# A change to a kernel

A Trainium2 kernel in Tile. Each change is traced through the code before it is run; then its result is given, and at the end why.

## The reference

~~~python
import numpy as np
import jax
import jax.numpy as jnp
def _softmax(x, axis=-1):
    return jax.nn.softmax(x, axis=axis)
def _gelu(x):
    return jax.nn.gelu(x, approximate=True)
def _silu(x):
    return jax.nn.silu(x)
def _sigmoid(x):
    return jax.nn.sigmoid(x)
def _layernorm(x, axis=-1, eps=1e-05):
    m = jnp.mean(x, axis=axis, keepdims=True)
    v = jnp.var(x, axis=axis, keepdims=True)
    return (x - m) / jnp.sqrt(v + eps)
def _scatter_add(tgt, idx, src, axis=0):
    return tgt.at[idx].add(src)
def _segment_sum(src, seg, n):
    return jax.ops.segment_sum(src, seg, n)
kernel_name = 'mk_adaln_d1_jaxref_r4_e0b12a'
def setup_inputs(seed: int=0):
    np.random.seed(seed)
    _w = jnp.asarray
    def _L0_attn_setup():
        import jax, jax.numpy as jnp
        import numpy as np
        key = jax.random.key(seed)
        k1, k2, k3 = jax.random.split(key, 3)
        N, S, D = (8, 512, 256)
        x = jax.random.normal(k1, (N, S, D), dtype=jnp.float32)
        std = np.sqrt(2.0 / D).astype(np.float32)
        w_lhs = jax.random.normal(k2, (1, 1, D), dtype=jnp.float32) * std
        w_rhs = jax.random.normal(k3, (1, 1, D), dtype=jnp.float32) * std
        return {'x': x, 'w_lhs': w_lhs, 'w_rhs': w_rhs}
    _L0_attn_in = _L0_attn_setup()
    def _L0_ffn_setup():
        import jax, jax.numpy as jnp
        import numpy as np
        HIDDEN = 256
        INTER = 1024
        key = jax.random.key(seed)
        k1, k2, k3, k4, k5 = jax.random.split(key, 5)
        hidden_states = jax.random.normal(k1, (4, 512, HIDDEN), dtype=jnp.float32)
        W1 = jax.random.normal(k2, (HIDDEN, INTER), dtype=jnp.float32) * (1.0 / np.sqrt(HIDDEN))
        b1 = jax.random.normal(k3, (INTER,), dtype=jnp.float32) * 0.02
        W2 = jax.random.normal(k4, (INTER, HIDDEN), dtype=jnp.float32) * (1.0 / np.sqrt(INTER))
        b2 = jax.random.normal(k5, (HIDDEN,), dtype=jnp.float32) * 0.02
        return {'hidden_states': hidden_states, 'W1': W1, 'b1': b1, 'W2': W2, 'b2': b2}
    _L0_ffn_in = _L0_ffn_setup()
    _L0_c = _w((lambda *s: np.random.randn(*s).astype(np.float32) * 0.05)(8, 256))
    _L0_wmod = _w((lambda *s: np.random.randn(*s).astype(np.float32) * 0.05)(256, 6 * 256) * 256 ** (-0.5))
    _d = {'L0_attn_x': _L0_attn_in['x'], 'L0_attn_w_lhs': _L0_attn_in['w_lhs'], 'L0_attn_w_rhs': _L0_attn_in['w_rhs'], 'L0_ffn_W1': _L0_ffn_in['W1'], 'L0_ffn_b1': _L0_ffn_in['b1'], 'L0_ffn_W2': _L0_ffn_in['W2'], 'L0_ffn_b2': _L0_ffn_in['b2'], 'L0_c': _L0_c, 'L0_wmod': _L0_wmod}
    _x0 = _d['L0_attn_x']
    _d['L0_attn_x'] = jax.random.normal(jax.random.fold_in(jax.random.key(seed), 1), (8, 1024, 256), dtype=_x0.dtype)
    del _x0
    return _d
def reference(L0_attn_x, L0_attn_w_lhs, L0_attn_w_rhs, L0_ffn_W1, L0_ffn_b1, L0_ffn_W2, L0_ffn_b2, L0_c, L0_wmod):
    def _L0_attn_ref(x, w_lhs, w_rhs):
        import jax, jax.numpy as jnp
        import numpy as np
        lhs = x * w_lhs
        rhs = x * w_rhs
        scores = jnp.einsum('nsd,ntd->nst', lhs, rhs)
        attn = jax.nn.softmax(scores, axis=2)
        return jnp.einsum('nst,ntd->nsd', attn, x)
    def _L0_ffn_ref(hidden_states, W1, b1, W2, b2):
        import jax, jax.numpy as jnp
        import numpy as np
        HIDDEN = 256
        INTER = 1024
        h = jax.nn.relu(jnp.einsum('bsh,hi->bsi', hidden_states, W1) + b1)
        return jnp.einsum('bsi,ih->bsh', h, W2) + b2
    x = L0_attn_x
    mod = (_silu(L0_c) @ L0_wmod).reshape(L0_c.shape[0], 6, 1, -1)
    sa, ca, ga, sb, cb, gb = (mod[:, 0], mod[:, 1], mod[:, 2], mod[:, 3], mod[:, 4], mod[:, 5])
    ga = (2 * (ga >= 0) - 1) * jnp.maximum(jnp.abs(ga), 0.25)
    gb = (2 * (gb >= 0) - 1) * jnp.maximum(jnp.abs(gb), 0.25)
    h = _layernorm(x, axis=-1) * (1 + ca) + sa
    x = x + ga * _L0_attn_ref(h, L0_attn_w_lhs, L0_attn_w_rhs)
    h = _layernorm(x, axis=-1) * (1 + cb) + sb
    x = x + gb * _L0_ffn_ref(h, L0_ffn_W1, L0_ffn_b1, L0_ffn_W2, L0_ffn_b2)
    return x
_drawn_inputs = setup_inputs
def setup_inputs(seed=0):
    import zlib
    import numpy as np
    out = dict(_drawn_inputs(seed))
    spreads = {}
    factors = {'L0_attn_w_lhs': 8.0, 'L0_attn_w_rhs': 8.0, 'L0_ffn_b1': 8.0, 'L0_ffn_b2': 8.0}
    for name, (base, spread) in spreads.items():
        noise = np.random.default_rng([zlib.crc32(name.encode()), seed]).standard_normal(out[name].shape)
        drawn = base * np.exp(spread * noise) if base else spread * noise
        out[name] = jnp.asarray(drawn.astype(out[name].dtype))
    for name, factor in factors.items():
        out[name] = (out[name] * factor).astype(out[name].dtype)
    return out
~~~

## The kernel

This version passes the check below.

~~~python
from contextlib import ExitStack
import concourse.bass as bass
import concourse.tile as tile
from concourse import bass_isa, mybir
from concourse.bass import ds, ts
from concourse.masks import make_identity
from concourse._compat import with_exitstack
F32 = mybir.dt.float32
F32R = mybir.dt.float32r
AF = mybir.ActivationFunctionType
ALU = mybir.AluOpType
PSUM = bass.MemoryType.PSUM
P = 128
EPS = 1e-5
GATE_MIN = 0.25
@with_exitstack
def adaln_block_kernel(
    ctx: ExitStack,
    tc: tile.TileContext,
    x: bass.AP,
    w_lhs: bass.AP,
    w_rhs: bass.AP,
    W1: bass.AP,
    b1: bass.AP,
    W2: bass.AP,
    b2: bass.AP,
    c: bass.AP,
    wmod: bass.AP,
    out: bass.AP,
):
    nc = tc.nc
    B, S, D = x.shape
    INTER = W1.shape[1]
    ND = D // P
    NI = INTER // P
    H = 512
    NH = S // H
    TH = H // P
    NT = S // P
    G = B * NH
    HW = D + 2
    const = ctx.enter_context(tc.tile_pool(name="const", bufs=1))
    sb = ctx.enter_context(tc.tile_pool(name="sb", bufs=2))
    ps = ctx.enter_context(tc.tile_pool(name="ps", bufs=2, space=PSUM))
    dram = ctx.enter_context(tc.tile_pool(name="dram", bufs=1, space=bass.MemoryType.DRAM))
    def bank(tag, name, bufs):
        return ps.tile([P, H], F32, tag=tag, name=name, bufs=bufs)
    def acc_bank(name):
        return bank("acc", name, 4)
    def tr_bank(name):
        return bank("tr", name, 2)
    def s_tile(name):
        return sb.tile([P, H], F32, tag="s", name=name, bufs=12)
    def row_tile(name):
        return sb.tile([P, D], F32, tag="row", name=name, bufs=4)
    c_sb = row_tile("c_sb")[:B]
    nc.sync.dma_start(out=c_sb, in_=c)
    NV = NI + 2 * ND
    vecs = const.tile([NV, P], F32, name="vecs")
    nc.scalar.dma_start(out=vecs[0:NI, :], in_=b1.rearrange("(k p) -> k p", p=P))
    nc.scalar.dma_start(
        out=vecs[NI : NI + ND, :], in_=w_lhs.rearrange("a b (k p) -> (a b k) p", p=P)
    )
    nc.scalar.dma_start(
        out=vecs[NI + ND : NV, :], in_=w_rhs.rearrange("a b (k p) -> (a b k) p", p=P)
    )
    wm = {}
    def load_wm(n, eng):
        for k in range(ND):
            wm[k, n] = s_tile(f"wm_{k}_{n}")
            eng.dma_start(out=wm[k, n], in_=wmod[ts(k, P), ts(n, H)])
    load_wm(0, nc.sync)
    xl_t = {}
    def load_x(b, g):
        t = sb.tile([P, TH, D], F32, tag="xl", name=f"xl_{b}_{g}", bufs=2)
        nc.sync.dma_start(
            out=t, in_=x[b, ds(g * H, H), :].rearrange("(t p) d -> p t d", p=P)
        )
        xl_t[b, g] = t
    load_x(0, 0)
    load_x(0, 1)
    load_wm(1, nc.scalar)
    load_wm(2, nc.scalar)
    b2_row = const.tile([P, D], F32, name="b2_row")
    nc.scalar.dma_start(out=b2_row, in_=b2.partition_broadcast(P))
    ident = const.tile([P, P], F32, name="ident")
    make_identity(nc, ident)
    neghalf = const.tile([P, TH], F32, name="neghalf")
    nc.gpsimd.memset(neghalf, -0.5)
    den = row_tile("den")[:B]
    nc.scalar.activation(den, c_sb, AF.Exp, scale=-1.0)
    nc.vector.tensor_scalar(den, den, 1.0, None, ALU.add)
    nc.vector.reciprocal(den, den)
    nc.vector.tensor_tensor(den, c_sb, den, ALU.mult)
    pt = tr_bank("pt_c")
    for k in range(ND):
        nc.tensor.transpose(pt[:, ts(k, B)], den[:, ts(k, P)], ident[:B, :B])
    nc.tensor.transpose(pt[:, ds(ND * B, NV)], vecs, ident[:NV, :NV])
    scT = const.tile([P, ND, B], F32, name="scT")
    nc.vector.tensor_copy(scT.rearrange("p k b -> p (k b)"), pt[:, : ND * B])
    cols = const.tile([P, NV], F32, name="cols")
    nc.vector.tensor_copy(cols, pt[:, ds(ND * B, NV)])
    b1_col = lambda i: cols[:, i : i + 1]
    wl_col = lambda k: cols[:, NI + k : NI + k + 1]
    wr_col = lambda k: cols[:, NI + ND + k : NI + ND + k + 1]
    rows_d = dram.tile([6, B, D], F32, name="rows_d")
    def modulation(n):
        pm = acc_bank(f"pm_{n}")
        for k in range(ND):
            nc.tensor.matmul(
                pm[:B, :], lhsT=scT[:, k, :], rhs=wm[k, n], start=(k == 0), stop=(k == ND - 1)
            )
        m = s_tile(f"mod_{n}").rearrange("p (s d) -> p s d", d=D)[:B]
        nc.vector.tensor_copy(m.rearrange("b s d -> b (s d)"), pm[:B, :])
        for j in range(2):
            s, v = 2 * n + j, m[:, j, :]
            if s in (1, 4):
                nc.vector.tensor_scalar(v, v, 1.0, None, ALU.add)
            if s in (2, 5):
                sign = row_tile(f"sign_{s}")[:B]
                neg = row_tile(f"neg_{s}")[:B]
                nc.vector.tensor_scalar(sign, v, 0.0, 2.0, ALU.is_ge, ALU.mult)
                nc.vector.tensor_scalar(sign, sign, -1.0, None, ALU.add)
                nc.vector.tensor_scalar(neg, v, -1.0, None, ALU.mult)
                nc.vector.tensor_tensor(v, v, neg, ALU.max)
                nc.vector.tensor_scalar(v, v, GATE_MIN, None, ALU.max)
                nc.vector.tensor_tensor(v, v, sign, ALU.mult)
            nc.sync.dma_start(out=rows_d[s], in_=v)
    rows_t = {}
    def load_rows(b, which):
        for s in which:
            t = sb.tile([P, D], F32, tag=f"r{s}", name=f"r{s}_{b}", bufs=1 if s < 2 else 2)
            nc.sync.dma_start(out=t, in_=rows_d[s, b : b + 1].partition_broadcast(P))
            rows_t[b, s] = t
    w1h = const.tile([P, ND, INTER], F32R, name="w1h")
    w1l = const.tile([P, ND, INTER], F32R, name="w1l")
    w2h = const.tile([P, NI, D], F32R, name="w2h")
    w2l = const.tile([P, NI, D], F32R, name="w2l")
    def split(hi, lo, src, eng):
        if eng is nc.scalar:
            nc.scalar.copy(hi, src)
        else:
            nc.vector.tensor_copy(hi, src)
        nc.vector.tensor_tensor(lo, src, hi.bitcast(F32), ALU.subtract)
    def load_w1(k, j):
        t = s_tile(f"w1s_{k}_{j}")
        nc.sync.dma_start(out=t, in_=W1[ts(k, P), ts(j, H)])
        split(w1h[:, k, ts(j, H)], w1l[:, k, ts(j, H)], t, nc.scalar)
    def load_w2(j):
        t = s_tile(f"w2s_{j}")
        nc.sync.dma_start(
            out=t.rearrange("p (i d) -> p i d", d=D),
            in_=W2[ds(j * 2 * P, 2 * P), :].rearrange("(i p) d -> p i d", p=P),
        )
        sl = lambda w: w[:, ts(j, 2), :].rearrange("p i d -> p (i d)")
        split(sl(w2h), sl(w2l), t, nc.scalar)
    def norm_stats(mv, src, name):
        st = sb.tile([P, nc.vector.BN_STATS_DIM], F32, tag="st", name=f"st_{name}", bufs=4)
        nc.vector.bn_stats(st, src)
        nc.vector.bn_aggr(mv, st)
    def rstd_of(r, var, n):
        nc.vector.tensor_scalar(r, var, EPS, None, ALU.add)
        nc.gpsimd.tensor_tensor(r, r, neghalf[:, :n], ALU.pow)
    hh = [const.tile([P, HW], F32R, name=f"hh_{t}") for t in range(NT)]
    hl = [const.tile([P, D], F32R, name=f"hl_{t}") for t in range(NT)]
    for t in range(NT):
        nc.gpsimd.memset(hh[t][:, D:HW].bitcast(F32), 1.0)
    h_t, T_t = {}, {}
    def ln1(b, g):
        xl = xl_t[b, g]
        mv = sb.tile([P, TH, 2], F32, tag="mva", name=f"mva_{b}_{g}")
        r = sb.tile([P, TH], F32, tag="ra", name=f"ra_{b}_{g}")
        for t in range(TH):
            norm_stats(mv[:, t, :], xl[:, t, :], f"a{b}_{g}_{t}")
        rstd_of(r, mv[:, :, 1], TH)
        h = sb.tile([P, TH, D], F32, tag="h", name=f"h_{b}_{g}", bufs=2)
        h_t[b, g] = h
        for t in range(TH):
            nc.vector.tensor_scalar(
                h[:, t, :], xl[:, t, :], mv[:, t, 0:1], r[:, t : t + 1],
                ALU.subtract, ALU.mult,
            )
        for t in range(0, TH, 2):
            hp = h[:, t : t + 2, :]
            for s, op in ((1, ALU.mult), (0, ALU.add)):
                row = rows_t[b, s].unsqueeze(1).broadcast_to([P, 2, D])
                nc.gpsimd.tensor_tensor(hp, hp, row, op)
    def transpose_h(b, g, k):
        h = h_t[b, g]
        if k == 0:
            for n in ("lh", "ll", "rh", "rl"):
                T_t[n, b, g] = sb.tile(
                    [P, ND, H], F32R, tag=f"{n}{g}", name=f"{n}_{b}_{g}", bufs=1
                )
        pt = tr_bank(f"pth_{b}_{g}_{k}")
        for t in range(TH):
            nc.tensor.transpose(pt[:, ts(t, P)], h[:, t, ts(k, P)], ident)
        for n, w in (("l", wl_col(k)), ("r", wr_col(k))):
            hi, lo = T_t[n + "h", b, g][:, k, :], T_t[n + "l", b, g][:, k, :]
            nc.scalar.activation(hi, pt, AF.Copy, scale=w)
            nc.vector.scalar_tensor_tensor(
                lo, pt, w, hi.bitcast(F32), ALU.mult, ALU.subtract
            )
    def split_h(b, t):
        src = h_t[b, t // TH][:, t % TH, :]
        split(hh[t][:, :D], hl[t], src, nc.scalar)
    S_t, M_t = {}, {}
    def put(b, g, j, c0, src):
        n = src.shape[1]
        if (b, g, j) not in S_t:
            S_t[b, g, j] = s_tile(f"s_{b}_{g}_{j}")
        nc.scalar.copy(S_t[b, g, j][:, ds(c0, n)], src)
        if (b, g) not in M_t:
            M_t[b, g] = sb.tile([P, H], F32, tag="m", name=f"m_{b}_{g}", bufs=2)
            assert n == H
            nc.vector.tensor_copy(M_t[b, g], src)
        else:
            m = M_t[b, g][:, ds(c0, n)]
            nc.vector.tensor_tensor(m, src, m, ALU.max)
    def score_rows(b, gt, i, gs, c0):
        pa = acc_bank(f"ps_{b}_{gt}_{i}_{gs}")
        o = pa[:, c0:H]
        n = 0
        for k in range(ND):
            for wn, mn in (("rh", "lh"), ("rh", "ll"), ("rl", "lh")):
                nc.tensor.matmul(
                    o,
                    lhsT=T_t[wn, b, gt][:, k, ts(i, P)],
                    rhs=T_t[mn, b, gs][:, k, c0:H],
                    start=(n == 0),
                    stop=(n == 3 * ND - 1),
                )
                n += 1
        return o
    def diagonal(b, g):
        base = g * TH
        for i in range(TH):
            c0 = min(i, TH - 2) * P
            put(b, g, base + i, c0, score_rows(b, g, i, g, c0))
        for i in range(1, TH):
            n = min(i, TH - 2)
            pt = tr_bank(f"pts_{b}_{g}_{i}")
            for q in range(n):
                nc.tensor.transpose(
                    pt[:, ts(q, P)], S_t[b, g, base + q][:, ts(i, P)], ident
                )
            put(b, g, base + i, 0, pt[:, : n * P])
    def scores(b, g):
        if g == 0:
            diagonal(b, 0)
            for i in range(TH):
                put(b, 0, TH + i, 0, score_rows(b, 1, i, 0, 0))
            for i in range(TH):
                pt = tr_bank(f"ptq_{b}_{i}")
                for q in range(TH):
                    nc.tensor.transpose(
                        pt[:, ts(q, P)], S_t[b, 0, TH + q][:, ts(i, P)], ident
                    )
                put(b, 1, i, 0, pt)
        else:
            diagonal(b, 1)
        mb = sb.tile([P, H], F32, tag="mb", name=f"mb_{b}_{g}", bufs=1)
        nc.gpsimd.partition_all_reduce(mb, M_t[b, g], P, bass_isa.ReduceOp.max)
        M_t[b, g, "all"] = mb
    P_t = {}
    def softmax_tile(b, g, j):
        s = S_t[b, g, j]
        nc.gpsimd.tensor_tensor(s, s, M_t[b, g, "all"], ALU.subtract)
        e = acc_bank(f"e_{b}_{g}_{j}")
        nc.scalar.activation(e, s, AF.Exp)
        ph = sb.tile([P, H], F32R, tag="ph", name=f"ph_{b}_{g}_{j}", bufs=NT)
        pl = sb.tile([P, H], F32R, tag="pl", name=f"pl_{b}_{g}_{j}", bufs=NT)
        split(ph, pl, e, nc.scalar)
        P_t[b, g, j] = (ph, pl)
    x2_t, xr_t, h2_t = {}, {}, {}
    def load_xr(b, g, i):
        t = sb.tile([P, D], F32, tag="xr", name=f"xr_{b}_{g}_{i}", bufs=3)
        nc.sync.dma_start(out=t, in_=x[b, ds((g * TH + i) * P, P), :])
        xr_t[b, g, i] = t
    def attend(b, g, i):
        po = acc_bank(f"po_{b}_{g}_{i}")
        for j in range(NT):
            ph, pl = P_t[b, g, j]
            for n, (w, m, wd) in enumerate(((ph, hh, HW), (ph, hl, D), (pl, hh, HW))):
                nc.tensor.matmul(
                    po[:, :wd],
                    lhsT=w[:, ts(i, P)],
                    rhs=m[j][:, :wd],
                    start=(j == 0 and n == 0),
                    stop=(j == NT - 1 and n == 2),
                )
        rl = sb.tile([P, 1], F32, tag="rl", name=f"rl_{b}_{g}_{i}", bufs=4)
        nc.vector.reciprocal(rl, po[:, D : D + 1])
        x2 = sb.tile([P, D], F32, tag="x2", name=f"x2_{b}_{g}_{i}", bufs=7)
        nc.vector.scalar_tensor_tensor(
            x2, po[:, :D], rl, rows_t[b, 2], ALU.mult, ALU.mult
        )
        nc.vector.tensor_tensor(x2, x2, xr_t[b, g, i], ALU.add)
        x2_t[b, g, i] = x2
    def ln2(b, g, i):
        if i == 0:
            h2_t[b, g] = tuple(
                sb.tile([P, ND, H], F32R, tag=f"h2{n}", name=f"h2{n}_{b}_{g}", bufs=1)
                for n in "hl"
            )
        x2 = x2_t[b, g, i]
        mv = sb.tile([P, 2], F32, tag="mvb", name=f"mvb_{b}_{g}_{i}", bufs=4)
        r = sb.tile([P, 1], F32, tag="rb", name=f"rb_{b}_{g}_{i}", bufs=4)
        norm_stats(mv, x2, f"b{b}_{g}_{i}")
        rstd_of(r, mv[:, 1:2], 1)
        xn = row_tile(f"xn_{b}_{g}_{i}")
        nc.vector.scalar_tensor_tensor(
            xn, x2, mv[:, 0:1], rows_t[b, 4], ALU.subtract, ALU.mult
        )
        nc.vector.scalar_tensor_tensor(xn, xn, r, rows_t[b, 3], ALU.mult, ALU.add)
        pt = tr_bank(f"ptx_{b}_{g}_{i}")[:, :D]
        for k in range(ND):
            nc.tensor.transpose(pt[:, ts(k, P)], xn[:, ts(k, P)], ident)
        hi, lo = (h2[:, :, ts(i, P)] for h2 in h2_t[b, g])
        split(hi, lo, pt.rearrange("p (k s) -> p k s", k=ND), nc.scalar)
    def ffn(b, g, hooks):
        hi, lo = h2_t[b, g]
        yb = [bank("y", f"py_{b}_{g}_{i}", 2) for i in range(TH // 2)]
        py = [yb[t // 2][:, ts(t % 2, D)] for t in range(TH)]
        f_t = {}
        def up(i):
            pf = acc_bank(f"pf_{b}_{g}_{i}")
            n = 0
            for k in range(ND):
                for w, m in ((w1h, hi), (w1h, lo), (w1l, hi)):
                    nc.tensor.matmul(
                        pf, lhsT=w[:, k, ts(i, P)], rhs=m[:, k, :],
                        start=(n == 0), stop=(n == 3 * ND - 1),
                    )
                    n += 1
            fh = sb.tile([P, H], F32R, tag="fh", name=f"fh_{b}_{g}_{i}", bufs=3)
            fl = sb.tile([P, H], F32R, tag="fl", name=f"fl_{b}_{g}_{i}", bufs=3)
            nc.scalar.activation(pf, pf, AF.Relu, bias=b1_col(i))
            split(fh, fl, pf, nc.scalar)
            f_t[i] = (fh, fl)
        def down(i):
            fh, fl = f_t[i]
            for t in range(TH):
                for n, (w, m) in enumerate(((fh, w2h), (fh, w2l), (fl, w2h))):
                    nc.tensor.matmul(
                        py[t], lhsT=w[:, ts(t, P)], rhs=m[:, i, :],
                        start=(i == 0 and n == 0 and t % 2 == 0),
                        stop=(i == NI - 1 and n == 2),
                        skip_group_check=True,
                    )
        LAG = 2
        for i in range(NI + LAG):
            if i < NI:
                up(i)
                for hook in hooks.get(i, ()):
                    hook()
            if i >= LAG:
                down(i - LAG)
        last = (b, g) == (B - 1, NH - 1)
        for t in range(TH):
            y = row_tile(f"y_{b}_{g}_{t}")
            x2 = x2_t[b, g, t]
            eng = nc.vector if last else nc.gpsimd
            nc.vector.tensor_tensor(y, py[t], b2_row, ALU.add)
            eng.tensor_tensor(y, y, rows_t[b, 5], ALU.mult)
            eng.tensor_tensor(x2, x2, y, ALU.add)
            nc.sync.dma_start(out=out[b, ds((g * TH + t) * P, P), :], in_=x2)
    modulation(0)
    load_rows(0, (0, 1))
    modulation(1)
    modulation(2)
    load_rows(0, (2, 3, 4, 5))
    for g in range(NH):
        ln1(0, g)
        for k in range(ND):
            transpose_h(0, g, k)
    for t in range(NT):
        split_h(0, t)
    for k in range(ND):
        for j in range(INTER // H):
            load_w1(k, j)
    for j in range(NI // 2):
        load_w2(j)
    scores(0, 0)
    for i in range(TH):
        load_xr(0, 0, i)
    for j in range(NT):
        softmax_tile(0, 0, j)
    for i in range(TH):
        attend(0, 0, i)
        ln2(0, 0, i)
    for q in range(G):
        b, g = divmod(q, NH)
        nxt = divmod(q + 1, NH) if q + 1 < G else None
        hooks = {i: [] for i in range(NI)}
        def at(i, f, *a):
            hooks[i].append(lambda: f(*a))
        if nxt:
            scores(*nxt)
            for i in range(TH):
                load_xr(*nxt, i)
            for j in range(NT):
                at(j, softmax_tile, *nxt, j)
        if g == 0 and b + 1 < B:
            load_x(b + 1, 0)
            load_x(b + 1, 1)
            load_rows(b + 1, (0, 1))
            at(1, ln1, b + 1, 0)
            at(4, transpose_h, b + 1, 0, 0)
            at(5, transpose_h, b + 1, 0, 1)
            at(4, ln1, b + 1, 1)
        if g == NH - 1 and b + 1 < B:
            load_rows(b + 1, (2, 3, 4, 5))
            for t in range(NT):
                at(t, split_h, b + 1, t)
        ffn(b, g, hooks)
        if nxt:
            for i in range(TH):
                attend(*nxt, i)
                ln2(*nxt, i)
                if g == 0 and b + 1 < B and i in (1, 2):
                    transpose_h(b + 1, 1, i - 1)
_INS = [
    "L0_attn_x",
    "L0_attn_w_lhs",
    "L0_attn_w_rhs",
    "L0_ffn_W1",
    "L0_ffn_b1",
    "L0_ffn_W2",
    "L0_ffn_b2",
    "L0_c",
    "L0_wmod",
]
def kernel(**inputs):
    import numpy as _np
    import concourse.bacc as _bacc
    import concourse.tile as _tile
    from concourse import mybir as _mybir
    from concourse.bass_utils import run_bass_kernel_spmd as _run
    nc = _bacc.Bacc("TRN2", target_bir_lowering=False, num_devices=1)
    arrays, args = {}, []
    for name in _INS:
        a = _np.ascontiguousarray(inputs[name])
        arrays[f"in_{name}_dram"] = a
        args.append(
            nc.dram_tensor(
                f"in_{name}_dram", a.shape, _mybir.dt.from_np(a.dtype), kind="ExternalInput"
            ).ap()
        )
    shape = tuple(inputs["L0_attn_x"].shape)
    args.append(nc.dram_tensor("out_0_dram", shape, F32, kind="ExternalOutput").ap())
    with _tile.TileContext(nc, schedule_with_timeline_sim=True) as tc:
        adaln_block_kernel(tc, *args)
    r = _run(nc, [arrays], core_ids=[0])
    return r.results[0]["out_0_dram"]
~~~

## The check

Each version is built for the chip and then run in the instruction-level simulator with its race detector on. The run must end, and the outputs must be finite and agree with the reference within bounds. A version can fail by a data race, a semaphore race, a deadlock, NaN or inf, wrong values, a read of memory that it has not written, or a refusal by the build. The simulator fills memory that was never written with NaN and refuses most reads of bytes that still belong to an earlier tile. Tile gives a tile its slot at its first write; tiles of one tag take their slots in the order in which the code first writes them, while other ready work may be reordered; a deadlock over slots is found when the kernel is built.

## Change 1, to the kernel above

~~~diff
--- before.py
+++ after.py
@@ -142,12 +142,14 @@
         else:
             nc.vector.tensor_copy(hi, src)
         nc.vector.tensor_tensor(lo, src, hi.bitcast(F32), ALU.subtract)
+    def stage(name):
+        return sb.tile([P, H], F32, tag="pl", name=name, bufs=NT)
     def load_w1(k, j):
-        t = s_tile(f"w1s_{k}_{j}")
+        t = stage(f"w1s_{k}_{j}")
         nc.sync.dma_start(out=t, in_=W1[ts(k, P), ts(j, H)])
         split(w1h[:, k, ts(j, H)], w1l[:, k, ts(j, H)], t, nc.scalar)
     def load_w2(j):
-        t = s_tile(f"w2s_{j}")
+        t = stage(f"w2s_{j}")
         nc.sync.dma_start(
             out=t.rearrange("p (i d) -> p i d", d=D),
             in_=W2[ds(j * 2 * P, 2 * P), :].rearrange("(i p) d -> p i d", p=P),
@@ -165,26 +167,28 @@
     hl = [const.tile([P, D], F32R, name=f"hl_{t}") for t in range(NT)]
     for t in range(NT):
         nc.gpsimd.memset(hh[t][:, D:HW].bitcast(F32), 1.0)
-    h_t, T_t = {}, {}
-    def ln1(b, g):
+    h_t, T_t, st_t = {}, {}, {}
+    def ln1_stats(b, g):
         xl = xl_t[b, g]
         mv = sb.tile([P, TH, 2], F32, tag="mva", name=f"mva_{b}_{g}")
         r = sb.tile([P, TH], F32, tag="ra", name=f"ra_{b}_{g}")
         for t in range(TH):
             norm_stats(mv[:, t, :], xl[:, t, :], f"a{b}_{g}_{t}")
         rstd_of(r, mv[:, :, 1], TH)
-        h = sb.tile([P, TH, D], F32, tag="h", name=f"h_{b}_{g}", bufs=2)
-        h_t[b, g] = h
-        for t in range(TH):
+        st_t[b, g] = (mv, r)
+        h_t[b, g] = sb.tile([P, TH, D], F32, tag="h", name=f"h_{b}_{g}", bufs=2)
+    def ln1_apply(b, g, j):
+        mv, r = st_t[b, g]
+        h = h_t[b, g]
+        for t in range(2 * j, 2 * j + 2):
             nc.vector.tensor_scalar(
-                h[:, t, :], xl[:, t, :], mv[:, t, 0:1], r[:, t : t + 1],
+                h[:, t, :], xl_t[b, g][:, t, :], mv[:, t, 0:1], r[:, t : t + 1],
                 ALU.subtract, ALU.mult,
             )
-        for t in range(0, TH, 2):
-            hp = h[:, t : t + 2, :]
-            for s, op in ((1, ALU.mult), (0, ALU.add)):
-                row = rows_t[b, s].unsqueeze(1).broadcast_to([P, 2, D])
-                nc.gpsimd.tensor_tensor(hp, hp, row, op)
+        hp = h[:, ds(2 * j, 2), :]
+        for s, op in ((1, ALU.mult), (0, ALU.add)):
+            row = rows_t[b, s].unsqueeze(1).broadcast_to([P, 2, D])
+            nc.gpsimd.tensor_tensor(hp, hp, row, op)
     def transpose_h(b, g, k):
         h = h_t[b, g]
         if k == 0:
@@ -232,42 +236,46 @@
                 )
                 n += 1
         return o
-    def diagonal(b, g):
+    def mirror(bank_of, name, src, c0, n, dst):
+        pt = bank_of(f"{name}_{c0}")
+        for q in range(n):
+            nc.tensor.transpose(pt[:, ts(q, P)], S_t[src[q]][:, ts(c0, P)], ident)
+        put(*dst, 0, pt[:, : n * P])
+    def scores(b, g):
         base = g * TH
+        steps = []
+        def direct(gt, i, c0):
+            put(b, g, gt * TH + i, c0, score_rows(b, gt, i, g, c0))
         for i in range(TH):
-            c0 = min(i, TH - 2) * P
-            put(b, g, base + i, c0, score_rows(b, g, i, g, c0))
+            steps.append(lambda i=i: direct(g, i, min(i, TH - 2) * P))
+        if g == 0:
+            for i in range(TH):
+                steps.append(lambda i=i: direct(1, i, 0))
         for i in range(1, TH):
-            n = min(i, TH - 2)
-            pt = tr_bank(f"pts_{b}_{g}_{i}")
-            for q in range(n):
-                nc.tensor.transpose(
-                    pt[:, ts(q, P)], S_t[b, g, base + q][:, ts(i, P)], ident
-                )
-            put(b, g, base + i, 0, pt[:, : n * P])
-    def scores(b, g):
+            src = [(b, g, base + q) for q in range(TH)]
+            steps.append(
+                lambda i=i: mirror(
+                    tr_bank, f"pts_{b}_{g}", src, i, min(i, TH - 2), (b, g, base + i)
+                )
+            )
         if g == 0:
-            diagonal(b, 0)
             for i in range(TH):
-                put(b, 0, TH + i, 0, score_rows(b, 1, i, 0, 0))
-            for i in range(TH):
-                pt = tr_bank(f"ptq_{b}_{i}")
-                for q in range(TH):
-                    nc.tensor.transpose(
-                        pt[:, ts(q, P)], S_t[b, 0, TH + q][:, ts(i, P)], ident
-                    )
-                put(b, 1, i, 0, pt)
-        else:
-            diagonal(b, 1)
+                src = [(b, 0, TH + q) for q in range(TH)]
+                steps.append(
+                    lambda i=i: mirror(acc_bank, f"ptq_{b}", src, i, TH, (b, 1, i))
+                )
+        return steps
+    def column_max(b, g):
         mb = sb.tile([P, H], F32, tag="mb", name=f"mb_{b}_{g}", bufs=1)
         nc.gpsimd.partition_all_reduce(mb, M_t[b, g], P, bass_isa.ReduceOp.max)
         M_t[b, g, "all"] = mb
     P_t = {}
-    def softmax_tile(b, g, j):
+    def shift(b, g, j):
         s = S_t[b, g, j]
         nc.gpsimd.tensor_tensor(s, s, M_t[b, g, "all"], ALU.subtract)
+    def expo(b, g, j):
         e = acc_bank(f"e_{b}_{g}_{j}")
-        nc.scalar.activation(e, s, AF.Exp)
+        nc.scalar.activation(e, S_t[b, g, j], AF.Exp)
         ph = sb.tile([P, H], F32R, tag="ph", name=f"ph_{b}_{g}_{j}", bufs=NT)
         pl = sb.tile([P, H], F32R, tag="pl", name=f"pl_{b}_{g}_{j}", bufs=NT)
         split(ph, pl, e, nc.scalar)
@@ -289,91 +297,110 @@
                     start=(j == 0 and n == 0),
                     stop=(j == NT - 1 and n == 2),
                 )
+        x2_t[b, g, i, "o"] = po
+    def residual(b, g, i):
+        po = x2_t[b, g, i, "o"]
         rl = sb.tile([P, 1], F32, tag="rl", name=f"rl_{b}_{g}_{i}", bufs=4)
-        nc.vector.reciprocal(rl, po[:, D : D + 1])
-        x2 = sb.tile([P, D], F32, tag="x2", name=f"x2_{b}_{g}_{i}", bufs=7)
-        nc.vector.scalar_tensor_tensor(
-            x2, po[:, :D], rl, rows_t[b, 2], ALU.mult, ALU.mult
-        )
-        nc.vector.tensor_tensor(x2, x2, xr_t[b, g, i], ALU.add)
+        x2 = sb.tile([P, D], F32, tag="x2", name=f"x2_{b}_{g}_{i}", bufs=9)
+        mv = sb.tile([P, 2], F32, tag="mvb", name=f"mvb_{b}_{g}_{i}", bufs=4)
+        r = sb.tile([P, 1], F32, tag="rb", name=f"rb_{b}_{g}_{i}", bufs=4)
         x2_t[b, g, i] = x2
-    def ln2(b, g, i):
+        st_t[b, g, i] = (mv, r)
+        return [
+            lambda: nc.vector.reciprocal(rl, po[:, D : D + 1]),
+            lambda: nc.vector.scalar_tensor_tensor(
+                x2, po[:, :D], rl, rows_t[b, 2], ALU.mult, ALU.mult
+            ),
+            lambda: nc.vector.tensor_tensor(x2, x2, xr_t[b, g, i], ALU.add),
+            lambda: norm_stats(mv, x2, f"b{b}_{g}_{i}"),
+            lambda: rstd_of(r, mv[:, 1:2], 1),
+        ]
+    def ln2_apply(b, g, i):
+        mv, r = st_t[b, g, i]
+        xn = row_tile(f"xn_{b}_{g}_{i}")
+        st_t[b, g, i, "x"] = xn
+        return [
+            lambda: nc.vector.scalar_tensor_tensor(
+                xn, x2_t[b, g, i], mv[:, 0:1], rows_t[b, 4], ALU.subtract, ALU.mult
+            ),
+            lambda: nc.vector.scalar_tensor_tensor(
+                xn, xn, r, rows_t[b, 3], ALU.mult, ALU.add
+            ),
+        ]
+    def ln2_transpose(b, g, i):
         if i == 0:
             h2_t[b, g] = tuple(
                 sb.tile([P, ND, H], F32R, tag=f"h2{n}", name=f"h2{n}_{b}_{g}", bufs=1)
                 for n in "hl"
             )
-        x2 = x2_t[b, g, i]
-        mv = sb.tile([P, 2], F32, tag="mvb", name=f"mvb_{b}_{g}_{i}", bufs=4)
-        r = sb.tile([P, 1], F32, tag="rb", name=f"rb_{b}_{g}_{i}", bufs=4)
-        norm_stats(mv, x2, f"b{b}_{g}_{i}")
-        rstd_of(r, mv[:, 1:2], 1)
-        xn = row_tile(f"xn_{b}_{g}_{i}")
-        nc.vector.scalar_tensor_tensor(
-            xn, x2, mv[:, 0:1], rows_t[b, 4], ALU.subtract, ALU.mult
-        )
-        nc.vector.scalar_tensor_tensor(xn, xn, r, rows_t[b, 3], ALU.mult, ALU.add)
+        xn = st_t[b, g, i, "x"]
         pt = tr_bank(f"ptx_{b}_{g}_{i}")[:, :D]
         for k in range(ND):
             nc.tensor.transpose(pt[:, ts(k, P)], xn[:, ts(k, P)], ident)
         hi, lo = (h2[:, :, ts(i, P)] for h2 in h2_t[b, g])
         split(hi, lo, pt.rearrange("p (k s) -> p k s", k=ND), nc.scalar)
-    def ffn(b, g, hooks):
+    f_t, y_t = {}, {}
+    def up(b, g, i):
         hi, lo = h2_t[b, g]
-        yb = [bank("y", f"py_{b}_{g}_{i}", 2) for i in range(TH // 2)]
-        py = [yb[t // 2][:, ts(t % 2, D)] for t in range(TH)]
-        f_t = {}
-        def up(i):
-            pf = acc_bank(f"pf_{b}_{g}_{i}")
-            n = 0
-            for k in range(ND):
-                for w, m in ((w1h, hi), (w1h, lo), (w1l, hi)):
-                    nc.tensor.matmul(
-                        pf, lhsT=w[:, k, ts(i, P)], rhs=m[:, k, :],
-                        start=(n == 0), stop=(n == 3 * ND - 1),
-                    )
-                    n += 1
-            fh = sb.tile([P, H], F32R, tag="fh", name=f"fh_{b}_{g}_{i}", bufs=3)
-            fl = sb.tile([P, H], F32R, tag="fl", name=f"fl_{b}_{g}_{i}", bufs=3)
-            nc.scalar.activation(pf, pf, AF.Relu, bias=b1_col(i))
-            split(fh, fl, pf, nc.scalar)
-            f_t[i] = (fh, fl)
-        def down(i):
-            fh, fl = f_t[i]
-            for t in range(TH):
-                for n, (w, m) in enumerate(((fh, w2h), (fh, w2l), (fl, w2h))):
-                    nc.tensor.matmul(
-                        py[t], lhsT=w[:, ts(t, P)], rhs=m[:, i, :],
-                        start=(i == 0 and n == 0 and t % 2 == 0),
-                        stop=(i == NI - 1 and n == 2),
-                        skip_group_check=True,
-                    )
-        LAG = 2
-        for i in range(NI + LAG):
-            if i < NI:
-                up(i)
-                for hook in hooks.get(i, ()):
-                    hook()
-            if i >= LAG:
-                down(i - LAG)
+        pf = acc_bank(f"pf_{b}_{g}_{i}")
+        n = 0
+        for k in range(ND):
+            for w, m in ((w1h, hi), (w1h, lo), (w1l, hi)):
+                nc.tensor.matmul(
+                    pf, lhsT=w[:, k, ts(i, P)], rhs=m[:, k, :],
+                    start=(n == 0), stop=(n == 3 * ND - 1),
+                )
+                n += 1
+        fh = sb.tile([P, H], F32R, tag="fh", name=f"fh_{b}_{g}_{i}", bufs=3)
+        fl = sb.tile([P, H], F32R, tag="fl", name=f"fl_{b}_{g}_{i}", bufs=3)
+        f_t[b, g, i] = (fh, fl)
+        return pf
+    def activate(b, g, i, pf):
+        fh, fl = f_t[b, g, i]
+        nc.scalar.activation(pf, pf, AF.Relu, bias=b1_col(i))
+        split(fh, fl, pf, nc.scalar)
+    def down(b, g, i):
+        if i == 0:
+            y_t[b, g] = [bank("y", f"py_{b}_{g}_{t}", 2) for t in range(TH // 2)]
+        fh, fl = f_t[b, g, i]
+        for t in range(TH):
+            for n, (w, m) in enumerate(((fh, w2h), (fh, w2l), (fl, w2h))):
+                nc.tensor.matmul(
+                    y_t[b, g][t // 2][:, ts(t % 2, D)],
+                    lhsT=w[:, ts(t, P)],
+                    rhs=m[:, i, :],
+                    start=(i == 0 and n == 0 and t % 2 == 0),
+                    stop=(i == NI - 1 and n == 2),
+                    skip_group_check=True,
+                )
+    def finish(b, g, t):
         last = (b, g) == (B - 1, NH - 1)
-        for t in range(TH):
-            y = row_tile(f"y_{b}_{g}_{t}")
-            x2 = x2_t[b, g, t]
-            eng = nc.vector if last else nc.gpsimd
-            nc.vector.tensor_tensor(y, py[t], b2_row, ALU.add)
-            eng.tensor_tensor(y, y, rows_t[b, 5], ALU.mult)
-            eng.tensor_tensor(x2, x2, y, ALU.add)
-            nc.sync.dma_start(out=out[b, ds((g * TH + t) * P, P), :], in_=x2)
+        y = row_tile(f"y_{b}_{g}_{t}")
+        x2 = x2_t[b, g, t]
+        nc.vector.tensor_tensor(y, y_t[b, g][t // 2][:, ts(t % 2, D)], b2_row, ALU.add)
+        nc.vector.tensor_tensor(y, y, rows_t[b, 5], ALU.mult)
+        (nc.vector if last else nc.gpsimd).tensor_tensor(x2, x2, y, ALU.add)
+        nc.sync.dma_start(out=out[b, ds((g * TH + t) * P, P), :], in_=x2)
+    def run(*lists):
+        for n in range(max(len(x) for x in lists)):
+            for x in lists:
+                if n < len(x):
+                    x[n]()
+    LAG = 2
+    KEEP = 2
     modulation(0)
     load_rows(0, (0, 1))
     modulation(1)
     modulation(2)
     load_rows(0, (2, 3, 4, 5))
     for g in range(NH):
-        ln1(0, g)
+        ln1_stats(0, g)
+        for j in range(TH // 2):
+            ln1_apply(0, g, j)
         for k in range(ND):
             transpose_h(0, g, k)
+    run(scores(0, 0))
+    column_max(0, 0)
     for t in range(NT):
         split_h(0, t)
     for k in range(ND):
@@ -381,45 +408,83 @@
             load_w1(k, j)
     for j in range(NI // 2):
         load_w2(j)
-    scores(0, 0)
     for i in range(TH):
         load_xr(0, 0, i)
     for j in range(NT):
-        softmax_tile(0, 0, j)
-    for i in range(TH):
-        attend(0, 0, i)
-        ln2(0, 0, i)
-    for q in range(G):
-        b, g = divmod(q, NH)
+        shift(0, 0, j)
+        expo(0, 0, j)
+    SUBS = {1: (0,), 2: (1, 2), 3: (3,), 4: (4, 5), 5: (6,), 6: (7,)}
+    EXPS = {2: (0,), 3: (1,), 4: (2, 3), 5: (4,), 6: (5, 6), 7: (7,)}
+    prev = None
+    for q in range(-1, G):
+        cur = divmod(q, NH) if q >= 0 else None
         nxt = divmod(q + 1, NH) if q + 1 < G else None
-        hooks = {i: [] for i in range(NI)}
-        def at(i, f, *a):
-            hooks[i].append(lambda: f(*a))
+        nb = cur[0] + 1 if cur else 0
+        first = cur is not None and cur[1] == 0 and nb < B
+        second = cur is not None and cur[1] == NH - 1 and nb < B
+        if cur:
+            if first:
+                load_x(nb, 0)
+                load_x(nb, 1)
+                load_rows(nb, (0, 1))
+            if second:
+                load_rows(nb, (2, 3, 4, 5))
+            for i in range(NI):
+                pf = up(*cur, i)
+                if nxt:
+                    for j in SUBS.get(i, ()):
+                        shift(*nxt, j)
+                    for j in EXPS.get(i, ()):
+                        expo(*nxt, j)
+                    if 2 <= i < 2 + TH:
+                        load_xr(*nxt, i - 2)
+                if prev and i < 2:
+                    for t in range(2 * i, 2 * i + 2):
+                        finish(*prev, t)
+                if first:
+                    if i in (0, 4):
+                        ln1_stats(nb, i // 4)
+                    if i in (2, 3):
+                        ln1_apply(nb, 0, i - 2)
+                    if i in (6, 7):
+                        ln1_apply(nb, 1, i - 6)
+                    if i in (4, 5):
+                        transpose_h(nb, 0, i - 4)
+                if second:
+                    split_h(nb, i)
+                activate(*cur, i, pf)
+                if LAG <= i < NI + LAG - KEEP:
+                    down(*cur, i - LAG)
+            for i in range(NI - LAG, NI - KEEP):
+                down(*cur, i)
+        after = []
         if nxt:
-            scores(*nxt)
-            for i in range(TH):
-                load_xr(*nxt, i)
-            for j in range(NT):
-                at(j, softmax_tile, *nxt, j)
-        if g == 0 and b + 1 < B:
-            load_x(b + 1, 0)
-            load_x(b + 1, 1)
-            load_rows(b + 1, (0, 1))
-            at(1, ln1, b + 1, 0)
-            at(4, transpose_h, b + 1, 0, 0)
-            at(5, transpose_h, b + 1, 0, 1)
-            at(4, ln1, b + 1, 1)
-        if g == NH - 1 and b + 1 < B:
-            load_rows(b + 1, (2, 3, 4, 5))
-            for t in range(NT):
-                at(t, split_h, b + 1, t)
-        ffn(b, g, hooks)
-        if nxt:
+            two = divmod(q + 2, NH) if q + 2 < G else None
             for i in range(TH):
                 attend(*nxt, i)
-                ln2(*nxt, i)
-                if g == 0 and b + 1 < B and i in (1, 2):
-                    transpose_h(b + 1, 1, i - 1)
+                if i >= 2:
+                    ln2_transpose(*nxt, i - 2)
+                if first and i < ND:
+                    transpose_h(nb, 1, i)
+                run(residual(*nxt, i), ln2_apply(*nxt, i - 1) if i else [])
+            run(ln2_apply(*nxt, TH - 1))
+            if two:
+                after = scores(*two)
+        if cur:
+            for i in range(NI - KEEP, NI):
+                down(*cur, i)
+        if nxt:
+            for f in after[:2]:
+                f()
+            ln2_transpose(*nxt, TH - 2)
+            for f in after[2:]:
+                f()
+            ln2_transpose(*nxt, TH - 1)
+            if after:
+                column_max(*two)
+        prev = cur
+    for t in range(TH):
+        finish(*prev, t)
 _INS = [
     "L0_attn_x",
     "L0_attn_w_lhs",
@@ -449,7 +514,9 @@
         )
     shape = tuple(inputs["L0_attn_x"].shape)
     args.append(nc.dram_tensor("out_0_dram", shape, F32, kind="ExternalOutput").ap())
-    with _tile.TileContext(nc, schedule_with_timeline_sim=True) as tc:
-        adaln_block_kernel(tc, *args)
+    E = _mybir.EngineType
+    with _tile.TileContext(nc) as tc:
+        with tc.manual_schedule(engines={E.PE, E.Activation, E.DVE, E.Pool}):
+            adaln_block_kernel(tc, *args)
     r = _run(nc, [arrays], core_ids=[0])
     return r.results[0]["out_0_dram"]
~~~

### Trace

1. Hunks in order.
- `stage` moves the W1/W2 staging tiles from tag `s` to tag `pl` (bufs 8).
- `ln1` splits into `ln1_stats` and `ln1_apply`, touching tags `mva`, `ra`, `h`.
- `diagonal`/`scores` become a list of deferred lambdas using `mirror`, touching `S_t`, `M_t` and banks `tr` and `acc`; `column_max` is separate.
- `softmax_tile` splits into `shift` and `expo`.
- `attend`/`ln2` split into `attend`, `residual`, `ln2_apply`, `ln2_transpose`; `x2` goes from 7 to 9 buffers.
- `ffn` splits into `up`, `activate`, `down`, `finish`; `run` interleaves lists.
- The main loop runs q = -1..G-1 with delayed `down` and `finish`.
- The four compute engines get a manual schedule.

2. Staging. Eight stage tiles of 2048 bytes take the eight `pl` slots. The first `expo` writes `pl_0_0_0` into the slot of `w1s_0_0`, whose last reader is the subtract in `split`, earlier in the code. Sizes match `[P, H]` at 4 bytes, so this closes.

3. Space. `x2` grows by 2048 bytes, near the limit. Const, with 32-byte padding: 512+1024+512+32+64+64 = 2208; weights 32768; `hh` 8×1056 = 8448; `hl` 8192; sum 51616. The `sb` pool: s 24576, row 4096, xl 8192, r0..r5 10240, st/mva/ra 256, h 8192, T tags 32768, m 4096, mb 2048, ph and pl 32768, xr 3072, rl/mvb/rb 384, x2 9216, h2 8192, fh and fl 12288; sum 160384. Total 212000 against about 208 KiB usable, as the Trainium skill's SBUF page gives it. It fits by less than 1,000 bytes. PSUM remains 4+2+2 = 8 banks.

4. Slots under a fixed engine order. Question: does any first write need a release that lies later on the manual engines?
- Tag `s`: wm and mod are indices 0..8; `scores(0,0)` takes 9..20, reusing used tiles; `scores(0,1)` takes 21..24, reusing S(0,0,0..3) after `expo(0,0,7)`; `scores(1,0)` takes 25..36, after the expos of (0,1).
- Tag `fh`: `activate(i)` reuses i-3, which `down(i-3)` consumed one trip earlier. At the boundary, the next group's `activate(0)` needs `down(5)`, issued at i=7.
- Tag `y`: `down(cur,0)` comes at i=2, after `finish(prev,...)` at i=0 and 1.
- Tag `x2`: group q+1, tile i, reuses an index at least five before group q's start plus i, so group q-1 or older; its `finish` ran at i<2 of trip q.
- Tag `xr` has three slots for four loads: the fourth DMA waits for `residual(nxt,0)`. It is on the sync queue, and no sync instruction needed before that residual follows it. No cycle.
- Tags `h`, `T`, `h2`, `row`, `m`, `mb`: old readers all precede the new first writes. For example `h2(nxt)` is written at attend i=2, after all eight `up(cur,i)`.

No deadlock emerges.

5. Pipeline order. `SUBS` covers 0..7 and `EXPS` 0..7, each `shift` before its `expo`. `split_h(nb,i)` at cur=(b,1) follows `attend(b,1)` and precedes `attend(nb,0)`. `transpose_h(nb,0,0)` at i=4 follows the applies at i=2 and 3. At q=-1, `two` is (0,1); at the end, `after` is empty. All keys exist when read.

6. The deferred lambdas of `scores`. The first mirror loop has `src = [(b, g, base + q) for q in range(TH)]` and appends `lambda i=i: mirror(tr_bank, f"pts_{b}_{g}", src, i, ...)`. Only `i` is bound as a default. Is `src` still the same when the lambda runs? `src` is a local of `scores`, and all steps run after `scores` has returned, through `run(scores(0, 0))` or the `after` loops. For g = 0 the second loop then executes `src = [(b, 0, TH + q) for q in range(TH)]`, rebinding that same local. The closures read the last binding.

By hand for `scores(0,0)`: steps 0..3 are direct diagonal tiles, steps 4..7 direct tiles S(0,0,4..7), and steps 8..10 the diagonal mirrors.
- Step 8 (i=1, n=1) should transpose `S_t[0,0,0][:, 128:256]`, but reads `S_t[0,0,4][:, 128:256]`.
- Step 9 (i=2, n=2) reads S(0,0,4) and S(0,0,5) instead of S(0,0,0) and S(0,0,1).
- Step 10 (i=3) does likewise.
- Steps 11..14 want TH+q and get it.

For g = 1 the second loop does not run, so `src` stays base+q = 4..7 keyed to (b,1), and those mirrors are right.

7. Is the wrong read legal? S(0,0,4) and S(0,0,5) were fully written by steps 4 and 5 (c0 = 0), so no unwritten or foreign memory is read, and Tile orders those accesses from the tiles named. Thus S(b,0,1)[:, 0:128], S(b,0,2)[:, 0:256] and S(b,0,3)[:, 0:256] receive scores between group 1 keys and group 0 queries in place of scores inside group 0.

8. Size of the effect. `put` also feeds the wrong values into `M_t`, so the column maximum covers what is stored: the exponent never exceeds 0, the denominator is at least 1, everything is finite. Queries 0..255 of every batch get false weights for keys in blocks 1 to 3. The weights `w_lhs` and `w_rhs` are scaled by 8, giving products near 0.5 per dimension and score spread near 8 over 256 dimensions, so the softmax is peaked and replaced blocks often decide the row. The gate has magnitude at least 0.25, so the error reaches the output plainly.

9. Operands. `mirror` via `acc_bank` writes PSUM from PE, read by ScalarE and VectorE; gpsimd ops in `finish`, `shift` and `ln1_apply` use SBUF only, as the Trainium skill's PSUM page requires. Whether `manual_schedule` takes these arguments is not visible in the printed lines.

10. Weighing. The space margin is thin but positive, and slots close without a cycle. The late binding of `src` is certain on every schedule and gives finite, badly wrong attention for half of the queries of group 0. The forecast is wrong values.

Verdict before the run: it gives wrong values (chance of passing: 3 in 100).

### Result

The version gave wrong values.

~~~text
output 0 (8, 1024, 256): relative error 8.661e-02 (under 2e-2 is asked for); farthest at (2, 252, 195): -1.490796685218811 for 0.016911789774894714
~~~

## Trying a fix

Step 6 found it: the mirrors of `scores(b, 0)` read `src` after its second binding. The message's farthest element, row 252 of batch 2, lies among queries 128 to 255, whose columns those mirrors fill, and 8.661e-02 against 2e-2 fits step 8's wrong blocks. A repair can bind `src` when each lambda is made.

~~~diff
--- before.py
+++ after.py
@@ -255,5 +255,5 @@
             src = [(b, g, base + q) for q in range(TH)]
             steps.append(
-                lambda i=i: mirror(
+                lambda i=i, src=src: mirror(
                     tr_bank, f"pts_{b}_{g}", src, i, min(i, TH - 2), (b, g, base + i)
                 )
@@ -263,5 +263,7 @@
                 src = [(b, 0, TH + q) for q in range(TH)]
                 steps.append(
-                    lambda i=i: mirror(acc_bank, f"ptq_{b}", src, i, TH, (b, 1, i))
+                    lambda i=i, src=src: mirror(
+                        acc_bank, f"ptq_{b}", src, i, TH, (b, 1, i)
+                    )
                 )
         return steps
~~~

Each mirror now keeps the list made for it, so steps 8 to 10 transpose tiles 0 and 1 of the group, written whole in the needed columns by the direct steps or, for none of them, by a later mirror. No tile, bank or byte is added, and the order of instructions stays. The failed run already built and ended without a race or deadlock. A second numeric fault hidden behind this one is the remaining risk, and a small one. Chance of passing: 94 in 100.

The patched version passed the check.

The run confirms the cause: with `src=src` the mirrors pass (the patched version was not run on a chip). The patch cures the fault and gives up no overlap and no part of the change. The first hunk does the work. The second was not tested alone and changes no value, because every trip of that loop binds an equal list and no later binding follows. The printed code shows no other place to mend.

## Why change 1 failed

The rule is Python's late binding of closure variables, and it comes from the code: a lambda reads a free name when it is called, while a default argument is fixed when the lambda is made. Before the change, `diagonal` and `scores` issued their transposes inside the loops at once, so none depended on a deferred name. A chip would be harmed too, because the wrong tiles are fixed in the instructions when the kernel is built.

The trace in hindsight. The forecast of wrong values was right, and step 6 decided it by asking what `src` holds when the stored lambdas run. One phrase in step 8 is too wide: "Queries 0..255 of every batch get false weights for keys in blocks 1 to 3". Queries 0 to 127 do, but for queries 128 to 255 only blocks 2 and 3 are false, because block 1 is written directly (`c0` is 128 for i = 1). The byte total in step 3 recounts correctly. Step 9 left open whether `manual_schedule` takes its arguments. The failing version ran to an output, which settles that, and the pass of the patched version bears out the slot order of step 4 for this check.

To carry over. When immediate calls become stored lambdas, check each free name they use for a rebinding between the making of the lambda and its call, here by a second loop that reuses `src`, and not only the loop index.
